# A change to a kernel

A Trainium2 kernel in Tile for eight cores. Each change is traced through the code before it is run; then its result is given, and at the end why.

## The inputs

From the reference program:

~~~python
kernel_name = 'mk_prb_d1_jaxref_r4_d312bd'
~~~

The reference program's inputs, by name, type and shape, before any split over the cores:

~~~text
L0_attn_x: bfloat16 [8, 1024, 256]
L0_attn_Wq: bfloat16 [256, 256]
L0_attn_Wk: bfloat16 [256, 256]
L0_attn_Wv: bfloat16 [256, 256]
L0_attn_Wo: bfloat16 [256, 256]
L0_ffn_col_emb: bfloat16 [16, 256]
L0_ffn_gate_w1: bfloat16 [256, 128]
L0_ffn_gate_b1: bfloat16 [128]
L0_ffn_gate_w2: bfloat16 [128, 16]
L0_ffn_gate_b2: bfloat16 [16]
L0_ffn_W_cols: bfloat16 [16, 256, 64]
L0_ffn_b_cols: bfloat16 [16, 64]
L0_ffn_proj_w: bfloat16 [1024, 256]
L0_ffn_proj_b: bfloat16 [256]
L0_ffn_ln_g: bfloat16 [256]
L0_ffn_ln_b: bfloat16 [256]
~~~

## The kernel

This version passes the check below. Lines that stand in the diff are not repeated here, as marked.

~~~python
import numpy as np
import concourse.bass as bass
from concourse import mybir
from concourse.libnrt import (
    PhysicalAddress,
    get_dma_mask_from_physical,
    logical_to_physical_core_id,
)
BF = mybir.dt.bfloat16
F32 = mybir.dt.float32
F16 = mybir.dt.float16
AF = mybir.ActivationFunctionType
OP = mybir.AluOpType
AX = mybir.AxisListType
ET = mybir.EngineType
SHIFT = 40.0
def input_shard_spec():
    return {"L0_attn_x": (("core_a", "core_b", "hbm"), None, None)}
def _rope_tables():
    inv = 1.0 / 10000.0 ** (np.arange(0, 16, 2, dtype=np.float64) / 16)
    ang = np.outer(np.arange(1024, dtype=np.float64), inv)
    full = np.concatenate([ang, ang], axis=1).T
    full = np.tile(full, (8, 1))
    return np.stack([np.cos(full), np.sin(full)], axis=1).astype(np.float16)
def _ident_rot():
    import ml_dtypes
    m = np.zeros((128, 256), np.float32)
    m[:, :128] = np.eye(128)
    for p in range(128):
        i = p % 16
        if i < 8:
            m[p + 8, 128 + p] = -1.0
        else:
# ... lines 34 to 67 stand in the diff
    out = outs[0]
    I = {k[3:]: v for k, v in ins.items()}
    x = I["attn_x"]
    cs_d = nc.inline_tensor(_rope_tables())
    ir_d = nc.inline_tensor(_ident_rot())
    mk_d = nc.inline_tensor(_masks())
# ... lines 74 to 80 stand in the diff
    ):
        def sb(shape, dt, name):
            return P1.tile(shape, dt, name=name)
        xs = sb([128, 8, 256], BF, "xs")
        xv = x[0].rearrange("(t p) d -> p t d", p=128)
        ir = sb([128, 256], BF, "ir")
        W = {n: sb([128, 2, 256], BF, n) for n in ("Wq", "Wk", "Wv", "Wo")}
        Wc = sb([128, 2, 16, 64], BF, "Wc")
        wcv = I["ffn_W_cols"][:, :, :].rearrange("c (k p) n -> k p c n", p=128)
        gw1 = sb([128, 2, 128], BF, "gw1")
# ... lines 91 to 97 stand in the diff
        pw = sb([128, 8, 256], BF, "pw")
        bcs = {n: sb([128, 256], BF, n) for n in ("proj_b", "ln_g", "ln_b")}
        def kp(n):
            return I[n][:, :].rearrange("(k p) d -> p k d", p=128)
        nc.scalar.dma_start(out=xs[:, 4:8, :], in_=xv[:, 4:8, :])
        nc.sync.dma_start(out=xs[:, 0:4, :], in_=xv[:, 0:4, :])
        nc.scalar.dma_start(out=ir[:], in_=ir_d[:, :])
        nc.sync.dma_start(out=W["Wk"][:], in_=kp("attn_Wk"))
        nc.gpsimd.dma_start(out=b1[:], in_=I["ffn_gate_b1"][:].unsqueeze(1))
        nc.gpsimd.dma_start(out=ce[:], in_=I["ffn_col_emb"][:, :])
        nc.gpsimd.dma_start(out=bc8[:], in_=I["ffn_b_cols"][:, :].rearrange("(j c) n -> j (c n)", c=2))
        nc.gpsimd.dma_start(out=mk[:], in_=mk_d[:, :])
        nc.sync.dma_start(out=W["Wq"][:], in_=kp("attn_Wq"))
        nc.sync.dma_start(out=gw1[:], in_=kp("ffn_gate_w1"))
        nc.sync.dma_start(out=Wc[:, 0], in_=wcv[0])
        nc.sync.dma_start(out=Wc[:, 1], in_=wcv[1])
        nc.sync.dma_start(out=cs[:], in_=cs_d[:, :, :])
        nc.sync.dma_start(out=W["Wv"][:], in_=kp("attn_Wv"))
        nc.sync.dma_start(out=W["Wo"][:], in_=kp("attn_Wo"))
        nc.sync.dma_start(out=gw2[:], in_=I["ffn_gate_w2"][:, :])
        nc.sync.dma_start(out=gb2[:], in_=I["ffn_gate_b2"][:].partition_broadcast(128))
        nc.sync.dma_start(out=pw[:], in_=I["ffn_proj_w"][:, :].rearrange("(j p) d -> p j d", p=128))
        for n in ("proj_b", "ln_g", "ln_b"):
# ... lines 121 to 129 stand in the diff
        nc.gpsimd.iota(rank16[:], pattern=[[-1, 16]], base=16, channel_multiplier=0, allow_small_or_imprecise_dtypes=True)
        st = sb([128, 8, 6], F32, "st")
        mv = sb([128, 8, 2], F32, "mv")
        rstd = sb([128, 8], F32, "rstd")
        xn = sb([128, 8, 256], BF, "xn")
        xnT = sb([128, 2, 1024], BF, "xnT")
        WT = {n: sb([128, 2, 2, 2, 128], BF, n + "T") for n in ("Wq", "Wk")}
        bcT = sb([128, 8], F32, "bcT")
# ... lines 138 to 155 stand in the diff
                for k in range(2):
                    nc.tensor.transpose(tp[:, k, t * 128:(t + 1) * 128], xn[:, 4 * hf + t, k * 128:(k + 1) * 128], ident)
            nc.vector.tensor_copy(out=xnT[:, :, 512 * hf:512 * hf + 512], in_=tp[:])
        def wt(n):
            ps = PB.tile([128, 2, 2, 256], F32, name="wps", tag="big")
            for ki in range(2):
                for do in range(2):
                    nc.tensor.matmul(ps[:, ki, do, :], W[n][:, do, ki * 128:(ki + 1) * 128], ir[:], start=(do == 0), stop=True, skip_group_check=True)
            nc.scalar.activation(WT[n][:].rearrange("p a b c d -> p (a b c d)"), ps[:].rearrange("p a b c -> p (a b c)"), AF.Copy)
        def half_mm(dst, w_of_k, c):
            for k in range(2):
                nc.tensor.matmul(dst, w_of_k(k), xnT[:, k, c * 512:(c + 1) * 512], start=(k == 0), stop=(k == 1))
        def rope(n, g, c):
            pa = PB.tile([128, 2, 512], F32, name="pa", tag="big")
            for r in range(2):
                half_mm(pa[:, r, :], lambda k: WT[n][:, k, g, r, :], c)
            t1 = P2.tile([128, 2, 512], BF, name="t1", tag="t1")
            cc = slice(c * 512, (c + 1) * 512)
            nc.vector.tensor_tensor(t1[:], pa[:], cs[:, :, cc], OP.mult)
            if n == "Wk":
                nc.vector.tensor_tensor(kT[:, g, cc], t1[:, 0, :], t1[:, 1, :], OP.add)
# ... lines 177 to 183 stand in the diff
            for c in range(2):
                half_mm(pc[:, c, :], lambda k: Wc[:, k, 2 * j:2 * j + 2, :].rearrange("p c n -> p (c n)"), c)
            nc.scalar.activation(ge[:, j, :], pc[:].rearrange("p a b -> p (a b)"), AF.Gelu, bias=bcT[:, j:j + 1])
        f = sb([128, 8, 256], F32, "f")
        xT = sb([128, 2, 1024], BF, "xT")
        chT = sb([128, 2, 2, 16], BF, "chT")
        L = sb([128, 8, 16], F32, "L")
        fs = sb([128, 8], F32, "fs")
        wts = sb([128, 8, 16], BF, "wts")
        wT = sb([16, 1024], BF, "wT")
        wbc = sb([128, 8, 1024], BF, "wbc")
        xpb = sb([128, 8, 256], BF, "xpb")
        xlb = sb([128, 8, 256], BF, "xlb")
        wd = nc.dram_tensor("w_bounce", [16, 1024], BF)
        VOT = sb([128, 2, 2, 256], BF, "VOT")
        sq = sb([16, 256], F32, "sq")
        ss = sb([16, 1], F32, "ss")
        rn = sb([16, 1], F32, "rn")
        c1 = sb([16, 256], F32, "c1")
# ... lines 203 to 240 stand in the diff
        gelu_col(1)
# ... lines 242 to 271 stand in the diff
            nc.vector.tensor_scalar(c1[:], ce[:], rn[:], None, OP.mult)
            nc.vector.tensor_reduce(out=sm[:], in_=c1[:], axis=AX.X, op=OP.add)
            nc.vector.tensor_scalar(sm[:], sm[:], 1.0 / 256, None, OP.mult)
            nc.vector.tensor_scalar(c1[:], c1[:], sm[:], None, OP.subtract)
            nc.vector.tensor_copy(out=hi[:, 0, :], in_=c1[:])
            nc.vector.tensor_tensor(hi[:, 1, :], c1[:], hi[:, 0, :], OP.subtract)
            tp = PM.tile([128, 2, 2, 16], BF, name="tpc", tag="misc")
            for k in range(2):
                for a in range(2):
                    nc.tensor.transpose(tp[:, k, a, :], hi[:, a, k * 128:(k + 1) * 128], ident[0:16, 0:16])
            nc.vector.tensor_copy(out=chT[:], in_=tp[:])
            nc.vector.tensor_scalar(fst[:], fst[:], 1e-12, None, OP.max)
# ... lines 284 to 296 stand in the diff
            for t in range(8):
                tt = slice(t * 128, (t + 1) * 128)
                for k in range(2):
                    nc.tensor.matmul(pg[:, t, 0:32], xT[:, k, tt], chT[:, k].rearrange("p a c -> p (a c)"), start=first, stop=True, skip_group_check=True)
                    first = False
                nc.tensor.matmul(pg[:, t, 32:48], hT[:, tt], gw2[:], start=False, stop=True, skip_group_check=True)
            gl = sb([128, 8, 16], F32, "gl")
            b3 = lambda a: a.unsqueeze(1).to_broadcast([128, 8, 16])
            pgs = sb([128, 8, 48], F32, "pgs")
            nc.vector.tensor_copy(out=pgs[:], in_=pg[:])
            nc.vector.tensor_tensor(gl[:], pgs[:, :, 32:48], b3(gb2[:]), OP.add)
            nc.vector.tensor_scalar(gl[:], gl[:], -80.0, None, OP.max)
            nc.scalar.activation(gl[:], gl[:], AF.Exp, scale=-1.0)
            nc.vector.tensor_scalar(gl[:], gl[:], 1.0, None, OP.add)
            nc.vector.reciprocal(out=gl[:], in_=gl[:])
            nc.vector.tensor_tensor(L[:], pgs[:, :, 0:16], pgs[:, :, 16:32], OP.add)
            b8 = lambda a: a.unsqueeze(2).to_broadcast([128, 8, 16])
            nc.vector.tensor_tensor(L[:], L[:], b8(fs[:]), OP.mult)
            nc.vector.tensor_tensor(L[:], L[:], gl[:], OP.add)
            mx = sb([128, 8], F32, "mx")
            nc.vector.tensor_reduce(out=mx[:], in_=L[:], axis=AX.X, op=OP.max)
            nc.vector.tensor_tensor(L[:], L[:], b8(mx[:]), OP.subtract)
            ex = sb([128, 8, 16], F32, "ex")
            nc.scalar.activation(ex[:], L[:], AF.Exp)
            se = sb([128, 8], F32, "se")
            nc.vector.tensor_reduce(out=se[:], in_=ex[:], axis=AX.X, op=OP.add)
            nc.vector.reciprocal(out=se[:], in_=se[:])
            eq = sb([128, 8, 16], F32, "eq")
            nc.vector.tensor_scalar(eq[:], L[:], 0.0, None, OP.is_ge)
            nc.vector.tensor_tensor(eq[:], eq[:], b3(rank16[:]), OP.mult)
            nc.vector.tensor_reduce(out=mx[:], in_=eq[:], axis=AX.X, op=OP.max)
            nc.vector.tensor_tensor(eq[:], eq[:], b8(mx[:]), OP.is_ge)
            nc.vector.tensor_tensor(wts[:], eq[:], b8(se[:]), OP.mult)
        def bg_w():
            tp = PM.tile([16, 1024], BF, name="tpw", tag="misc")
            for t in range(8):
                nc.tensor.transpose(tp[:, t * 128:(t + 1) * 128], wts[:, t, :], ident)
            nc.vector.tensor_copy(out=wT[:], in_=tp[:])
            nc.sync.dma_start(out=wd[:, :], in_=wT[:])
            for c2 in range(2):
                nc.sync.dma_start(
                    out=wbc[64 * c2:64 * c2 + 64],
# ... lines 339 to 377 stand in the diff
            for si, items in enumerate(u[6]):
                flat.append((u, si, items))
        avt = {}
        def do_scores(s):
# ... lines 382 to 484 stand in the diff
~~~

## The check

Each version is built for the chip and then run in the instruction-level simulator with its race detector on. The run must end, and the outputs must be finite and agree with the reference within bounds. A version can fail by a data race, a semaphore race, a deadlock, NaN or inf, wrong values, a read of memory that it has not written, or a refusal by the build. The simulator fills memory that was never written with NaN and refuses most reads of bytes that still belong to an earlier tile. Tile gives a tile its slot at its first write; tiles of one tag take their slots in the order in which the code first writes them, while other ready work may be reordered; a deadlock over slots is found when the kernel is built.

## Change 1, to the kernel above

~~~diff
--- before.py
+++ after.py
@@ -34,34 +34,26 @@
             m[p - 8, 128 + p] = 1.0
     return m.astype(ml_dtypes.bfloat16)
 def _masks():
-    m = np.zeros((128, 8), np.float32)
+    m = np.zeros((128, 4), np.float32)
     for p in range(128):
-        m[p, p // 16] = 1.0
+        m[p, (p // 16) % 4] = 1.0
     return m
 def _steps():
     units = []
     for g in range(2):
-        for mp in range(4):
-            steps = []
-            for kb in range(6):
-                qb0 = max(4, kb)
-                steps.append([(i, 0, 2 * mp + i, 1, kb, qb0, 8 - qb0) for i in range(2)])
-            steps.append([(i, o, 2 * mp + i, 1, kb, kb, 8 - kb) for i in range(2) for (o, kb) in ((0, 6), (256, 7))])
-            units.append(("A", g, 2 * mp, 2, 4, 4, steps))
+        for e in range(4):
+            steps = [[(0, e, 1, kb, max(4, kb), 8 - max(4, kb))] for kb in range(6)]
+            steps.append([(0, e, 1, 6, 6, 2), (256, e, 1, 7, 7, 1)])
+            units.append(("A", g, e, 1, 4, 4, steps))
     for g in range(2):
-        for mp in range(4):
-            steps = [
-                [(i, 256 * kb, 2 * mp + i, 1, kb, 2, 2) for i in range(2) for kb in range(2)],
-                [(i, o, 2 * mp + i, 1, kb, kb, 4 - kb) for i in range(2) for (o, kb) in ((0, 2), (256, 3))],
-            ]
-            units.append(("B", g, 2 * mp, 2, 2, 2, steps))
+        for e in range(4):
+            steps = [[(0, e, 1, 0, 2, 2), (256, e, 1, 1, 2, 2)], [(0, e, 1, 2, 2, 2), (256, e, 1, 3, 3, 1)]]
+            units.append(("B", g, e, 1, 2, 2, steps))
     for g in range(2):
-        for mq in range(2):
-            steps = [[(i, 256 * kb, 4 * mq + 2 * i, 2, kb, 1, 1) for i in range(2) for kb in range(2)]]
-            units.append(("C", g, 4 * mq, 4, 1, 1, steps))
+        for e in (0, 2):
+            units.append(("C", g, e, 2, 1, 1, [[(0, e, 2, 0, 1, 1), (256, e, 2, 1, 1, 1)]]))
     for g in range(2):
-        steps = [[(i, 0, 4 * i, 4, 0, 0, 1) for i in range(2)]]
-        units.append(("D", g, 0, 8, 0, 1, steps))
+        units.append(("D", g, 0, 4, 0, 1, [[(0, 0, 4, 0, 0, 1)]]))
     return units
 def kernel(tc, ins, outs):
     nc = tc.nc
@@ -74,7 +66,7 @@
     with (
         tc.sbuf_pool(name="cst", bufs=1) as P1,
         tc.sbuf_pool(name="wk", bufs=2) as P2,
-        tc.sbuf_pool(name="pp", bufs=4) as PP,
+        tc.sbuf_pool(name="pp", bufs=6) as PP,
         tc.psum_pool(name="big", bufs=3) as PB,
         tc.psum_pool(name="av", bufs=1) as PA,
         tc.psum_pool(name="misc", bufs=1) as PM,
@@ -91,7 +83,7 @@
         b1 = sb([128, 1], BF, "b1")
         bc8 = sb([8, 128], BF, "bc8")
         cs = sb([128, 2, 1024], F16, "cs")
-        mk = sb([128, 8], F32, "mk")
+        mk = sb([128, 4], F32, "mk")
         gw2 = sb([128, 16], BF, "gw2")
         ce = sb([16, 256], BF, "ce")
         gb2 = sb([128, 16], BF, "gb2")
@@ -121,9 +113,9 @@
             nc.sync.dma_start(out=bcs[n][:], in_=I["ffn_" + n][:].partition_broadcast(128))
         ident = ir[:, 0:128]
         eps = sb([128, 1], F32, "eps")
-        nc.gpsimd.memset(eps[:], 1e-5)
+        nc.vector.memset(eps[:], 1e-5)
         wz = sb([128, 512], BF, "wz")
-        nc.gpsimd.memset(wz[:], 0.0)
+        nc.vector.memset(wz[:], 0.0)
         va = sb([128, 8, 16, 17], BF, "va")
         nc.gpsimd.memset(va[:, :, :, 16:17], 1.0)
         rank16 = sb([128, 16], F32, "rank16")
@@ -138,18 +130,21 @@
         hT = sb([128, 1024], BF, "hT")
         ge = sb([128, 8, 1024], BF, "ge")
         kT = sb([128, 2, 1024], BF, "kT")
-        qm = sb([128, 2, 8, 1024], BF, "qm")
-        def stats(t):
-            nc.vector.bn_stats(out=st[:, t, :], in_=xs[:, t, :])
-            nc.vector.bn_aggr(out=mv[:, t, :], in_=st[:, t, :])
+        qm = sb([128, 2, 4, 1024], BF, "qm")
+        junk = sb([128, 256], F32, "junk")
+        sums = sb([128, 2, 3], F32, "sums")
+        nmr = sb([128, 8], F32, "nmr")
+        def act_stats(t):
+            i = t - 5
+            nc.scalar.activation(junk[:], xs[:, t, :], AF.Square, accum_out=sums[:, 1, i:i + 1])
+            nc.scalar.activation(junk[:], xs[:, t, :], AF.Identity, accum_out=sums[:, 0, i:i + 1])
         def sqrt_var(hf):
             ts = slice(4 * hf, 4 * hf + 4)
             nc.scalar.activation(rstd[:, ts], mv[:, ts, 1], AF.Sqrt, bias=eps[:])
-        def norm(hf):
-            ts = slice(4 * hf, 4 * hf + 4)
-            nc.vector.reciprocal(out=rstd[:, ts], in_=rstd[:, ts])
-            for t in range(4 * hf, 4 * hf + 4):
-                nc.vector.tensor_scalar(xn[:, t, :], xs[:, t, :], mv[:, t, 0:1], rstd[:, t:t + 1], OP.subtract, OP.mult)
+        def norm(t):
+            nc.vector.tensor_scalar(xn[:, t, :], xs[:, t, :], mv[:, t, 0:1], rstd[:, t:t + 1], OP.subtract, OP.mult)
+        def norm_act(t):
+            nc.scalar.activation(xn[:, t, :], xs[:, t, :], AF.Identity, bias=nmr[:, t:t + 1], scale=rstd[:, t:t + 1])
         def xn_tr(hf, pool, tag):
             tp = pool.tile([128, 2, 512], BF, name="tp", tag=tag)
             for t in range(4):
@@ -177,7 +172,7 @@
             else:
                 qr = P2.tile([128, 512], BF, name="qr", tag="qr")
                 nc.vector.tensor_tensor(qr[:], t1[:, 0, :], t1[:, 1, :], OP.add)
-                for m in range(8):
+                for m in range(4):
                     nc.vector.tensor_scalar(qm[:, g, m, cc], qr[:], mk[:, m:m + 1], None, OP.mult)
         def gelu_col(j):
             pc = PB.tile([128, 2, 512], F32, name="pc", tag="big")
@@ -203,38 +198,59 @@
         sm = sb([16, 1], F32, "sm")
         hi = sb([16, 2, 256], BF, "hi")
         fst = sb([128, 8], F32, "fst")
+        def bg_v(t2):
+            pv = PM.tile([128, 2, 256], F32, name="pv", tag="misc")
+            for t in range(2):
+                tt = 2 * t2 + t
+                for k in range(2):
+                    nc.tensor.matmul(pv[:, t, :], xnT[:, k, tt * 128:(tt + 1) * 128], VOT[:, 0, k, :], start=(t == 0 and k == 0), stop=True, skip_group_check=True)
+            nc.vector.tensor_copy(out=va[:, 2 * t2:2 * t2 + 2, :, 0:16], in_=pv[:].rearrange("p t (h d) -> p t h d", d=16))
         pro = tc.manual_schedule(engines={ET.PE, ET.Activation, ET.DVE})
         pro.__enter__()
         nc.scalar.preload_act_table_set("sqrt_and_others")
         wp = PB.tile([128, 2, 512], F32, name="wp", tag="big")
         for i in range(8):
             nc.tensor.matmul(wp[:, i % 2, :], wz[:, 0:128], wz[:], start=True, stop=True)
-        for t in range(4):
-            stats(t)
+        for t in range(5):
+            nc.vector.bn_stats(out=st[:, t, :], in_=xs[:, t, :])
+            if t:
+                nc.vector.bn_aggr(out=mv[:, t - 1, :], in_=st[:, t - 1, :])
+        nc.vector.bn_aggr(out=mv[:, 4, :], in_=st[:, 4, :])
+        act_stats(5)
+        act_stats(6)
         sqrt_var(0)
-        stats(4)
-        norm(0)
-        for t in range(5, 8):
-            stats(t)
+        act_stats(7)
         wt("Wk")
+        nc.vector.reciprocal(out=rstd[:, 0:4], in_=rstd[:, 0:4])
+        for t in range(3):
+            norm(t)
+        nc.vector.tensor_scalar(mv[:, 5:8, 0], sums[:, 0, :], 1.0 / 256, None, OP.mult)
+        norm(3)
+        msq = sb([128, 3], F32, "msq")
+        nc.vector.tensor_tensor(msq[:], mv[:, 5:8, 0], mv[:, 5:8, 0], OP.mult)
+        nc.vector.scalar_tensor_tensor(mv[:, 5:8, 1], sums[:, 1, :], 1.0 / 256, msq[:], OP.mult, OP.subtract)
+        sqrt_var(1)
+        nc.vector.reciprocal(out=rstd[:, 4:8], in_=rstd[:, 4:8])
+        nc.vector.scalar_tensor_tensor(nmr[:, 6:8], mv[:, 6:8, 0], -1.0, rstd[:, 6:8], OP.mult, OP.mult)
+        norm(4)
+        norm(5)
+        norm_act(6)
+        norm_act(7)
         xn_tr(0, PM, "misc")
-        sqrt_var(1)
-        norm(1)
         wt("Wq")
-        half_mm0 = PB.tile([128, 2, 512], F32, name="hps", tag="big")
-        hps = half_mm0
+        hps = PB.tile([128, 2, 512], F32, name="hps", tag="big")
         half_mm(hps[:, 0, :], lambda k: gw1[:, k, :], 0)
         xn_tr(1, PA, "av")
-        nc.vector.tensor_tensor(fst[:], rstd[:], rstd[:], OP.mult)
-        nc.vector.tensor_tensor(fst[:], fst[:], mv[:, :, 1], OP.mult)
-        nc.vector.tensor_tensor(sq[:], ce[:], ce[:], OP.mult)
-        nc.vector.tensor_reduce(out=ss[:], in_=sq[:], axis=AX.X, op=OP.add)
-        nc.scalar.activation(fst[:], fst[:], AF.Sqrt, scale=256.0)
-        nc.scalar.activation(rn[:], ss[:], AF.Sqrt)
         pt = PM.tile([128, 8], BF, name="pt", tag="misc")
         nc.tensor.transpose(pt[:], bc8[:], ident[0:8, 0:8])
         nc.vector.tensor_copy(out=bcT[:], in_=pt[:])
         half_mm(hps[:, 1, :], lambda k: gw1[:, k, :], 1)
+        nc.vector.tensor_tensor(fst[:], rstd[:], rstd[:], OP.mult)
+        nc.vector.tensor_tensor(sq[:], ce[:], ce[:], OP.mult)
+        nc.vector.tensor_tensor(fst[:], fst[:], mv[:, :, 1], OP.mult)
+        nc.vector.tensor_reduce(out=ss[:], in_=sq[:], axis=AX.X, op=OP.add)
+        nc.scalar.activation(fst[:], fst[:], AF.Sqrt, scale=256.0)
+        nc.scalar.activation(rn[:], ss[:], AF.Sqrt)
         nc.scalar.activation(hT[:], hps[:].rearrange("p a b -> p (a b)"), AF.Gelu, bias=b1[:])
         gelu_col(0)
         rope("Wk", 0, 0)
@@ -242,30 +258,21 @@
         rope("Wq", 0, 1)
         for j in range(2, 8):
             gelu_col(j)
+            if j == 4:
+                rope("Wk", 0, 1)
             if j == 5:
-                rope("Wk", 0, 1)
+                vo = PM.tile([128, 2, 2, 2, 128], BF, name="vo", tag="misc")
+                for a, n in enumerate(("Wv", "Wo")):
+                    for ki in range(2):
+                        for do in range(2):
+                            nc.tensor.transpose(vo[:, a, ki, do, :], W[n][:, do, ki * 128:(ki + 1) * 128], ident)
+                nc.vector.tensor_copy(out=VOT[:].rearrange("p a b c -> p (a b c)"), in_=vo[:].rearrange("p a b c d -> p (a b c d)"))
+            if j == 6:
+                bg_v(0)
         pre = nc.scalar.preload_act_table_set("natural_log_exp_and_others")
         pro.__exit__(None, None, None)
         aft = tc.issue_after(pre.ins)
         aft.__enter__()
-        vo = PM.tile([128, 2, 2, 2, 128], BF, name="vo", tag="misc")
-        for a, n in enumerate(("Wv", "Wo")):
-            for ki in range(2):
-                for do in range(2):
-                    nc.tensor.transpose(vo[:, a, ki, do, :], W[n][:, do, ki * 128:(ki + 1) * 128], ident)
-        nc.vector.tensor_copy(out=VOT[:].rearrange("p a b c -> p (a b c)"), in_=vo[:].rearrange("p a b c d -> p (a b c d)"))
-        def bg_v(t2):
-            def run():
-                pv = PM.tile([128, 2, 256], F32, name="pv", tag="misc")
-                for t in range(2):
-                    tt = 2 * t2 + t
-                    for k in range(2):
-                        nc.tensor.matmul(pv[:, t, :], xnT[:, k, tt * 128:(tt + 1) * 128], VOT[:, 0, k, :], start=(t == 0 and k == 0), stop=True, skip_group_check=True)
-                nc.vector.tensor_copy(out=va[:, 2 * t2:2 * t2 + 2, :, 0:16], in_=pv[:].rearrange("p t (h d) -> p t h d", d=16))
-            return run
-        def bg_rope(n, g, c):
-            return lambda: rope(n, g, c)
-        bg_v(0)()
         def bg_ce():
             nc.vector.tensor_scalar(rn[:], rn[:], 1e-12, None, OP.max)
             nc.vector.reciprocal(out=rn[:], in_=rn[:])
@@ -284,13 +291,11 @@
             nc.vector.reciprocal(out=fst[:], in_=fst[:])
             nc.vector.tensor_tensor(fs[:], fst[:], rstd[:], OP.mult)
         def bg_x(hf):
-            def run():
-                tp = PM.tile([128, 2, 512], BF, name="tp2", tag="misc")
-                for t in range(4):
-                    for k in range(2):
-                        nc.tensor.transpose(tp[:, k, t * 128:(t + 1) * 128], xs[:, 4 * hf + t, k * 128:(k + 1) * 128], ident)
-                nc.vector.tensor_copy(out=xT[:, :, 512 * hf:512 * hf + 512], in_=tp[:])
-            return run
+            tp = PM.tile([128, 2, 512], BF, name="tp2", tag="misc")
+            for t in range(4):
+                for k in range(2):
+                    nc.tensor.transpose(tp[:, k, t * 128:(t + 1) * 128], xs[:, 4 * hf + t, k * 128:(k + 1) * 128], ident)
+            nc.vector.tensor_copy(out=xT[:, :, 512 * hf:512 * hf + 512], in_=tp[:])
         def bg_gate():
             pg = PM.tile([128, 8, 48], F32, name="pg", tag="misc")
             first = True
@@ -339,39 +344,27 @@
                     in_=wd[:, :].rearrange("(j c) t -> c j t", c=2)[c2].partition_broadcast(64),
                 )
         def bg_comb(j):
-            def run():
-                nc.vector.tensor_tensor(ge[:, j, :], ge[:, j, :], wbc[:, j, :], OP.mult)
-            return run
+            nc.vector.tensor_tensor(ge[:, j, :], ge[:, j, :], wbc[:, j, :], OP.mult)
         def bg_pre(t):
-            def run():
-                nc.gpsimd.tensor_tensor(xpb[:, t, :], xn[:, t, :], bcs["proj_b"][:], OP.add)
-                nc.gpsimd.tensor_tensor(xlb[:, t, :], xs[:, t, :], bcs["ln_b"][:], OP.add)
-            return run
+            nc.gpsimd.tensor_tensor(xpb[:, t, :], xn[:, t, :], bcs["proj_b"][:], OP.add)
+            nc.gpsimd.tensor_tensor(xlb[:, t, :], xs[:, t, :], bcs["ln_b"][:], OP.add)
         def bg_y(t):
-            def run():
-                py = PM.tile([128, 256], F32, name="py", tag="misc")
-                for j in range(8):
-                    nc.tensor.matmul(py[:], ge[:, j, t * 128:(t + 1) * 128], pw[:, j, :], start=(j == 0), stop=(j == 7))
-                y = P2.tile([128, 256], F32, name="y", tag="y")
-                nc.vector.tensor_tensor(y[:], py[:], xpb[:, t, :], OP.add)
-                s6 = P2.tile([128, 6], F32, name="s6", tag="s6")
-                m2 = P2.tile([128, 2], F32, name="m2", tag="m2")
-                r2 = P2.tile([128, 1], F32, name="r2", tag="r2")
-                nc.vector.bn_stats(out=s6[:], in_=y[:])
-                nc.vector.bn_aggr(out=m2[:], in_=s6[:])
-                nc.scalar.activation(r2[:], m2[:, 1:2], AF.Ln, bias=eps[:])
-                nc.scalar.activation(r2[:], r2[:], AF.Exp, scale=-0.5)
-                z = P2.tile([128, 256], BF, name="z", tag="z")
-                nc.vector.tensor_scalar(z[:], y[:], m2[:, 0:1], r2[:], OP.subtract, OP.mult)
-                nc.vector.tensor_tensor(z[:], z[:], bcs["ln_g"][:], OP.mult)
-                nc.vector.tensor_tensor(f[:, t, :], z[:], xlb[:, t, :], OP.add)
-            return run
-        bg = [bg_v(1), bg_x(0), bg_v(2), bg_x(1), bg_v(3), bg_ce, bg_gate, bg_w]
-        bg += [bg_rope("Wk", 1, 0), bg_rope("Wq", 1, 1), bg_rope("Wk", 1, 1)]
-        bg += [bg_pre(t) for t in range(8)]
-        bg += [bg_comb(j) for j in range(8)]
-        bg += [bg_rope("Wq", 0, 0), bg_rope("Wq", 1, 0)]
-        bg += [bg_y(t) for t in (4, 5, 6, 7, 2, 3, 1, 0)]
+            py = PM.tile([128, 256], F32, name="py", tag="misc")
+            for j in range(8):
+                nc.tensor.matmul(py[:], ge[:, j, t * 128:(t + 1) * 128], pw[:, j, :], start=(j == 0), stop=(j == 7))
+            y = P2.tile([128, 256], F32, name="y", tag="y")
+            nc.vector.tensor_tensor(y[:], py[:], xpb[:, t, :], OP.add)
+            s6 = P2.tile([128, 6], F32, name="s6", tag="s6")
+            m2 = P2.tile([128, 2], F32, name="m2", tag="m2")
+            r2 = P2.tile([128, 1], F32, name="r2", tag="r2")
+            nc.vector.bn_stats(out=s6[:], in_=y[:])
+            nc.vector.bn_aggr(out=m2[:], in_=s6[:])
+            nc.scalar.activation(r2[:], m2[:, 1:2], AF.Ln, bias=eps[:])
+            nc.scalar.activation(r2[:], r2[:], AF.Exp, scale=-0.5)
+            z = P2.tile([128, 256], BF, name="z", tag="z")
+            nc.vector.tensor_scalar(z[:], y[:], m2[:, 0:1], r2[:], OP.subtract, OP.mult)
+            nc.vector.tensor_tensor(z[:], z[:], bcs["ln_g"][:], OP.mult)
+            nc.vector.tensor_tensor(f[:, t, :], z[:], xlb[:, t, :], OP.add)
         o = sb([128, 8, 256], BF, "o")
         flat = []
         for u in _steps():
@@ -382,103 +375,140 @@
             (name, g, _, _, _, _, _), si, items = flat[s]
             sc = PB.tile([128, 2, 512], F32, name="sc", tag="big")
             P = PP.tile([128, 2, 512], BF, name="P", tag="P")
-            started = set()
-            for (i, off, m0, nh, kb, qb0, nqb) in items:
-                nc.tensor.matmul(
-                    sc[:, i, off:off + 128 * nqb * nh],
-                    kT[:, g, kb * 128:(kb + 1) * 128],
-                    qm[:, g, m0:m0 + nh, qb0 * 128:(qb0 + nqb) * 128],
-                    start=(i not in started), stop=True, skip_group_check=True,
-                )
-                started.add(i)
-            w = max(off + 128 * nqb * nh for (_, off, _, nh, _, _, nqb) in items)
+            for n, (off, e0, ne, kb, qb0, nqb) in enumerate(items):
+                for i in range(2):
+                    pr = slice(64 * i, 64 * i + 64)
+                    nc.tensor.matmul(
+                        sc[:, i, off:off + 128 * nqb * ne],
+                        kT[pr, g, kb * 128:(kb + 1) * 128],
+                        qm[pr, g, e0:e0 + ne, qb0 * 128:(qb0 + nqb) * 128],
+                        start=(n == 0), stop=True, skip_group_check=True,
+                    )
+            w = max(off + 128 * nqb * ne for (off, e0, ne, kb, qb0, nqb) in items)
             nc.scalar.activation(P[:, :, 0:w], sc[:, :, 0:w], AF.Exp, bias=-SHIFT, scale=0.25)
-            for off, nh in sorted({(off, nh) for (i, off, m0, nh, kb, qb0, nqb) in items if kb == qb0}):
-                blk = P[:, :, off:off + 128 * nh].rearrange("p b (h q) -> p b h q", h=nh)
-                nc.gpsimd.affine_select(blk, blk, pattern=[[0, 2], [0, nh], [1, 128]], compare_op=OP.is_ge, fill=0.0, base=0, channel_multiplier=-1)
+            for (off, e0, ne, kb, qb0, nqb) in items:
+                if kb == qb0:
+                    blk = P[:, :, off:off + 128 * ne].rearrange("p b (h q) -> p b h q", h=ne)
+                    nc.gpsimd.affine_select(blk, blk, pattern=[[0, 2], [0, ne], [1, 128]], compare_op=OP.is_ge, fill=0.0, base=0, channel_multiplier=-1)
             return P
         def do_av(s, P):
-            (name, g, mb, ns, base, nq, steps), si, items = flat[s]
+            (name, g, eb, ns, base, nq, steps), si, items = flat[s]
             if si == 0:
-                avt["t"] = PA.tile([128, nq, ns, 17], F32, name="avp", tag="av")
+                avt["t"] = PA.tile([128, nq, 2, ns, 17], F32, name="avp", tag="av")
             av = avt["t"]
             first = si == 0
-            for (i, off, m0, nh, kb, qb0, nqb) in items:
-                for hh in range(nh):
-                    for b in range(nqb):
-                        c0 = off + 128 * (hh * nqb + b)
-                        nc.tensor.matmul(
-                            av[:, qb0 + b - base, m0 + hh - mb, :],
-                            P[:, i, c0:c0 + 128],
-                            va[:, kb, 8 * g + m0 + hh, :],
-                            start=first, stop=True, skip_group_check=True,
-                        )
-                        first = False
+            for (off, e0, ne, kb, qb0, nqb) in items:
+                for i in range(2):
+                    for hh in range(ne):
+                        for b in range(nqb):
+                            c0 = off + 128 * (hh * nqb + b)
+                            nc.tensor.matmul(
+                                av[:, qb0 + b - base, i, e0 + hh - eb, :],
+                                P[:, i, c0:c0 + 128],
+                                va[:, kb, 8 * g + 4 * i + e0 + hh, :],
+                                start=first, stop=True, skip_group_check=True,
+                            )
+                            first = False
             if si == len(steps) - 1:
-                rec = P2.tile([128, nq, ns], F32, name="rec", tag="rec")
-                nc.vector.reciprocal(out=rec[:], in_=av[:, :, :, 16])
-                c0 = 128 * g + 16 * mb
-                dst = o[:, base:base + nq, c0:c0 + 16 * ns].rearrange("p t (h d) -> p t h d", d=16)
-                nc.vector.tensor_tensor(dst, av[:, :, :, 0:16], rec[:].unsqueeze(3).to_broadcast([128, nq, ns, 16]), OP.mult)
-        def finish(n, t):
-            def run():
-                tp = PM.tile([128, 2, 128], BF, name="tpo", tag="misc")
+                rec = P2.tile([128, nq, 2, ns], F32, name="rec", tag="rec")
+                nc.vector.reciprocal(out=rec[:], in_=av[:, :, :, :, 16])
+                dst = o[:, base:base + nq, 128 * g:128 * g + 128].rearrange("p t (i e d) -> p t i e d", i=2, d=16)[:, :, :, eb:eb + ns, :]
+                for q in range(nq if ns > 1 else 1):
+                    qs = slice(q, q + 1) if ns > 1 else slice(0, nq)
+                    if ns > 1:
+                        nc.vector.tensor_tensor(dst[:, 0], av[:, 0, :, :, 0:16], rec[:, 0].unsqueeze(3).to_broadcast([128, 2, ns, 16]), OP.mult)
+                    else:
+                        nc.vector.tensor_tensor(dst[:, :, :, 0], av[:, :, :, 0, 0:16], rec[:, :, :, 0].unsqueeze(3).to_broadcast([128, nq, 2, 16]), OP.mult)
+        PIECES = {"A0": (4, 5), "A1": (6, 7), "B": (2, 3), "C": (1,), "D": (0,)}
+        ovw = out[:, :, :].rearrange("r (t p) d -> p t r d", p=128)
+        land = {n: sb([128, len(ts), 8, 256], BF, "land" + n) for n, ts in PIECES.items()}
+        resp = {n: sb([128, len(ts), 256], BF, "res" + n) for n, ts in PIECES.items()}
+        oTt = {}
+        def fin1(n, pool=PM, tag="misc"):
+            ts = PIECES[n]
+            tp = pool.tile([128, len(ts), 2, 128], BF, name="tpo", tag=tag)
+            for i, t in enumerate(ts):
                 for k in range(2):
-                    nc.tensor.transpose(tp[:, k, :], o[:, t, k * 128:(k + 1) * 128], ident)
-                oT = P2.tile([128, 2, 128], BF, name="oT", tag="oT")
-                nc.vector.tensor_copy(out=oT[:], in_=tp[:])
-                po = PM.tile([128, 256], F32, name="po", tag="misc")
+                    nc.tensor.transpose(tp[:, i, k, :], o[:, t, k * 128:(k + 1) * 128], ident)
+            oTt[n] = P2.tile([128, len(ts), 2, 128], BF, name="oT", tag="oT")
+            nc.vector.tensor_copy(out=oTt[n][:], in_=tp[:])
+        def fin2(n, pool=PM, tag="misc"):
+            ts = PIECES[n]
+            po = pool.tile([128, len(ts), 256], F32, name="po", tag=tag)
+            for i in range(len(ts)):
                 for k in range(2):
-                    nc.tensor.matmul(po[:], oT[:, k, :], VOT[:, 1, k, :], start=(k == 0), stop=(k == 1))
-                nc.vector.tensor_tensor(resp[n][:, t - fin[n][0], :], po[:], f[:, t, :], OP.add)
-            return run
-        fin = {"A": [4, 5, 6, 7], "B": [2, 3], "C": [1], "D": [0]}
-        ovw = out[:, :, :].rearrange("r (t p) d -> r p t d", p=128)
-        land = {n: sb([128, 8, len(fin[n]), 256], BF, "land" + n) for n in fin}
-        resp = {n: sb([128, len(fin[n]), 256], BF, "res" + n) for n in fin}
-        def send(cc, sem, n):
-            ts = slice(fin[n][0], fin[n][-1] + 1)
-            def go():
-                for arm in tc.SwitchCoreId([ET.Pool, ET.SP]):
-                    rank = arm.logical % 8
-                    base = arm.logical - rank
-                    def phys(r):
-                        return logical_to_physical_core_id(base + r, arm.node_id_4, trn_type="TRN2")
-                    def mask(r):
-                        return get_dma_mask_from_physical(phys(r), phys(0))
-                    if rank != 0:
-                        pa = PhysicalAddress.from_phys(phys(0), node_id=arm.node_id_4)
-                        cc.remote_dma(
-                            land[n][:, rank], resp[n][:],
-                            remote_sem=sem, pid=pa.pnc, routing_id=pa.rid, dma_engine_mask=mask(rank),
-                        )
-                    else:
-                        cc.wait_entry_barrier(synchronizes=[land[n][:]])
-                        cnt = sum(bin(mask(r)).count("1") for r in range(1, 8))
-                        cc.wait_inc(sem, cnt, acquire=[land[n][:]])
-                        nc.sync.dma_start(out=ovw[0][:, ts, :], in_=resp[n][:])
-                        for r in range(1, 8):
-                            nc.sync.dma_start(out=ovw[r][:, ts, :], in_=land[n][:, r])
-            return go
-        LAG = 2
+                    nc.tensor.matmul(po[:, i, :], oTt[n][:, i, k, :], VOT[:, 1, k, :], start=(i == 0 and k == 0), stop=True, skip_group_check=True)
+            nc.vector.tensor_tensor(resp[n][:], po[:], f[:, ts[0]:ts[-1] + 1, :], OP.add)
+        def send(n):
+            ts = PIECES[n]
+            sem = cc.sems[list(PIECES).index(n)]
+            nc.sync.dma_start(out=ovw[:, ts[0]:ts[-1] + 1, 0, :], in_=resp[n][:])
+            for arm in tc.SwitchCoreId([ET.Pool, ET.SP]):
+                rank = arm.logical % 8
+                base = arm.logical - rank
+                def phys(r):
+                    return logical_to_physical_core_id(base + r, arm.node_id_4, trn_type="TRN2")
+                def mask(r):
+                    return get_dma_mask_from_physical(phys(r), phys(0))
+                if rank != 0:
+                    pa = PhysicalAddress.from_phys(phys(0), node_id=arm.node_id_4)
+                    cc.remote_dma(
+                        land[n][:, :, rank, :], resp[n][:],
+                        remote_sem=sem, pid=pa.pnc, routing_id=pa.rid, dma_engine_mask=mask(rank),
+                    )
+                else:
+                    cc.wait_entry_barrier(synchronizes=[land[n][:]])
+                    cnt = sum(bin(mask(r)).count("1") for r in range(1, 8))
+                    cc.wait_inc(sem, cnt, acquire=[land[n][:]])
+                    for i, t in enumerate(ts):
+                        nc.sync.dma_start(out=ovw[:, t, 1:8, :], in_=land[n][:, i, 1:8, :])
+        slots = {}
+        def at(b, fn, *args):
+            slots.setdefault(b, []).append((fn, args))
+        at(0, bg_v, 1)
+        at(1, bg_v, 2)
+        at(2, bg_v, 3)
+        at(3, bg_x, 0)
+        at(4, bg_x, 1)
+        at(5, bg_ce)
+        at(6, bg_gate)
+        at(7, rope, "Wk", 1, 0)
+        at(8, rope, "Wq", 1, 1)
+        at(9, bg_w)
+        at(10, rope, "Wk", 1, 1)
+        for t in range(8):
+            at(2 + t, bg_pre, t)
+        for j in range(8):
+            at(11 + j // 2, bg_comb, j)
+        for i, t in enumerate((4, 5, 6, 7, 2, 3, 1, 0)):
+            at(16 + i, bg_y, t)
+        at(24, rope, "Wq", 0, 0)
+        at(25, rope, "Wq", 1, 0)
+        at(30, fin1, "A0")
+        at(31, fin2, "A0")
+        at(31, send, "A0")
+        at(32, fin1, "A1")
+        at(33, fin2, "A1")
+        at(33, send, "A1")
+        at(38, fin1, "B")
+        at(39, fin2, "B")
+        at(39, send, "B")
+        at(40, fin1, "C", PB, "big")
+        at(41, fin2, "C", PB, "big")
+        at(41, send, "C")
+        at(42, fin1, "D", PB, "big")
+        at(43, fin2, "D", PB, "big")
+        at(43, send, "D")
         pend = []
-        ns_total = len(flat)
-        last_of = {}
-        for s, (u, si, items) in enumerate(flat):
-            last_of[u[0]] = s
-        with tc.collective(replica_groups=[list(range(8))], shared_outs=[land[n][:] for n in "ABCD"], sems=4) as cc:
-            for s in range(ns_total + LAG):
-                if s < ns_total:
-                    pend.append(do_scores(s))
-                if s >= LAG:
-                    r = s - LAG
-                    do_av(r, pend[r])
-                    for i, n in enumerate("ABCD"):
-                        if last_of[n] == r:
-                            bg += [finish(n, t) for t in fin[n]]
-                            bg.append(send(cc, cc.sems[i], n))
-                if bg:
-                    bg.pop(0)()
-            while bg:
-                bg.pop(0)()
+        N = len(flat)
+        with tc.collective(replica_groups=[list(range(8))], shared_outs=[land[n][:] for n in PIECES], sems=len(PIECES)) as cc, tc.manual_schedule(engines={ET.PE}):
+            for b in range(max(slots) + 1):
+                for s in (2 * b, 2 * b + 1):
+                    if s < N:
+                        pend.append(do_scores(s))
+                for s in (2 * b - 3, 2 * b - 2):
+                    if 0 <= s < N:
+                        do_av(s, pend[s])
+                for fn, args in slots.get(b, ()):
+                    fn(*args)
         aft.__exit__(None, None, None)
~~~

### Trace

1. Diff, in order.
 - `_masks` gives 4 columns with `(p // 16) % 4`, `_steps` gives one-sided items `(off, e0, ne, kb, qb0, nqb)`, and `PP` has 6 buffers.
 - `mk` is `[128, 4]`. The `eps` and `wz` memsets move to VectorE. `qm` shrinks to 4 masks. `junk`, `sums` and `nmr` are new.
 - Statistics of x tiles 5 to 7 move to ScalarE, and norms of tiles 6 and 7 too.
 - The prologue is reordered, and `vo` and `bg_v(0)` move into it.
 - The closures become plain functions.
 - Scores use 64-partition operands, `av` gains an axis of 2, and the output pieces become five with five semaphores. `land` is reordered, and a table `slots` places the background work under PE manual order.

2. Masks and heads. `qm[pr, g, e0:e0+ne, ...]` with `pr = slice(64 * i, 64 * i + 64)`. Partition 64i+16e+d belongs to head 4i+e of group g, and mask e keeps exactly those 16 rows in each half. The contraction over 64 rows is therefore head 4i+e. The value side reads `va[:, kb, 8 * g + 4 * i + e0 + hh, :]`, the same head. The rope loop `for m in range(4)` writes all four masks.

3. Do the two row halves write one PSUM bank? The Trainium skill's PSUM page says that different row tiles may not write one bank at the same time. `sc` is `[128, 2, 512]` F32, so `sc[:, 0]` and `sc[:, 1]` are one 2 KiB bank each, and row half i writes only `sc[:, i, ...]`. Reuse of the slot lies behind the ScalarE exp that reads both halves. No two row tiles meet in a bank.

4. Accumulation flags and coverage of `sc`. `start=(n == 0)` is given once per bank i; item 1 lands at columns with clear bits and overwrites.
 - A, kb=0: columns 0–511, w=512. kb=5: qb0=5, nqb=3, w=384. Last step: 0–255 and 256–383, w=384.
 - B step 0: 0–255 and 256–511. Step 1: w=384.
 - C: 2×128 at 0 and at 256, w=512. D: 4×128, w=512.
 
 The exp reads `0:w`, all of it written. The causal mask goes to items with `kb == qb0`: A 4 to 7, B 2 and 3, C 1, D 0, each over the first 128·ne columns. With ne=1 that is the diagonal block; with ne above 1, nqb is 1, so each head's block is diagonal.

5. `do_av` indices. `c0 = off + 128 * (hh * nqb + b)` matches the layout (head, query). The target is `av[:, qb0 + b - base, i, e0 + hh - eb, :]`. For A kb=7: index 3, i, 0. For C, e=2: index 0, i, 0 and 1. For D: 0 to 3. The largest tile is 4·2·17·4 = 544 bytes, one bank. One start per unit clears the bank, and each element's first write then overwrites.
 
 Normalisation: with ns=1, `dst[:, :, :, 0]` is [128, nq, 2, 16], as are the av view and the broadcast of rec. With ns above 1, nq is 1 and all are [128, 2, ns, 16]. Only av is in PSUM, so the one-PSUM-input rule holds.

6. Statistics. `act_stats(5)` writes `sums[:, 1, 0]` and `sums[:, 0, 0]`; 6 and 7 fill columns 1 and 2. Mean = sum/256, and the variance is `sums[:, 1, :] * 1/256 - msq`, in F32. Tiles 0 to 4 get bn_aggr: the loop does 0 to 3, and the line after it does 4. `sqrt_var(1)` reads `mv[:, 4:8, 1]`, all written. `nmr` is formed for 6:8 and read only at 6 and 7: -mean·rstd, so scale·x+bias is right. The sqrt set holding Square and Identity is consistent with the ScalarE page's filler functions; the accumulator output goes to F32.

7. Can the fixed order of PE, ACT and DVE in the prologue block? ACT: stats 5, 6, sqrt_var(0), stats 7, Wk copy, sqrt_var(1), norm_act 6 and 7, Wq copy. sqrt_var(0) needs bn_aggr 3, which DVE issues before any ACT product that it waits on. DVE's mean of 5:8 needs stats 7, ahead of the Wk copy. sqrt_var(1) needs DVE's msq chain, earlier than the reciprocal that needs sqrt_var(1). norm_act needs `nmr`, issued before norm(4). PE does wt("Wk") before xn_tr(0), so the ACT copy has its input. No cycle here.
 
 Slots of "big": wp, Wk, Wq, then hps in wp's slot, pc0 in Wk's, pa in Wq's; each release precedes its successor in every queue's order. "misc": tp, pt, vo, pv, each followed at once by its DVE copy. "av" holds the xn_tr(1) tile, released by its copy.

8. Are values ready in program order? VOT is written at j == 5, `bg_v(0)` runs at j == 6, and bg_v(1) to (3) at blocks 0 to 2. av step 2 (kb=2) is in block 2, step 4 in block 3, step 6 (kb 6, 7) in block 4: each later than its writer. Group 1 of A starts at s=28, block 14; its ropes are at 7, 8 and 10. B starts at s=56, block 28; `rope("Wq", 0, 0)` is at 24 and the group-1 one at 25. The gate (6) precedes bg_w (9), comb (11 to 14) and y (16 to 23); bg_pre ends at block 9.

9. Ends of pieces. N = 56+16+4+2 = 78. do_av(55) falls in block 29, and fin1 A0 is at 30. do_av(71) is in block 37, B at 38. do_av(75) is in block 39, C at 40. do_av(77) is in block 40, D at 42. `range(max(slots) + 1)` runs to 43, so none is dropped. f is complete by block 23.

10. P buffers: before do_av(2b-3), scores 2b-3 to 2b+1 are alive, five of six. Under PE order, each sc waits only for an earlier exp, and each new av tile for the old unit's DVE product, whose PE inputs are earlier. With slots taken in first-write order, no wait points forward. `po` is [128, 2, 256] F32, one bank; `start=(i == 0 and k == 0)` leaves the second tile's columns clear, so they overwrite first and then add. fin1 and fin2 for C and D use "big", within its size.

11. Exchange. `land` is [128, tiles, 8, 256]; rank r writes `land[n][:, :, rank, :]`, shape equal to resp, stepping inside a partition only. Five pieces take five distinct semaphores, and rank 0 waits for the sum of mask bits with `acquire=[land[n][:]]` before it reads slices 1:8. Slice 0 is never read. The stores are [128, 7, 256] on both sides.
 
 Does `nc.sync.dma_start(out=ovw[:, ts[0]:ts[-1] + 1, 0, :], ...)`, now on every rank, harm rank 0? Other ranks write row 0 of their own `out`. If `out` were one shared tensor they would collide, but the remote copy into rank 0's SBUF points to separate tensors. The declaration is not printed.

12. Space: `qm` drops by 16 KiB per partition; two more P buffers add 4 KiB and junk 1 KiB; land and resp keep their totals. No growth.

13. Weighing: no fault was found. The riskiest new access is the pair of 64-row matmuls running beside each other, closed by `sc[:, i, off:off+128 * nqb * ne]`, one bank per half. The remaining doubt is the unconditional store to row 0 and the builder's treatment of manual PE order inside the collective. The forecast is a pass.

Verdict before the run: it passes the check (chance of passing: 82 in 100).

### Result

The version was refused by the build.

~~~text
AssertionError: expected contiguous dims after the partition dim: ap=[[4096, 128], [2048, 2], [1, 256]]
~~~

## Trying a fix

The message, which names no call, wants the dims after the partition dim contiguous and shows [[4096, 128], [2048, 2], [1, 256]]. For a two-tile piece `land` is [128, 2, 8, 256]: a partition row is 2·8·256 = 4096 elements, a tile step is 8·256 = 2048, and `land[n][:, :, rank, :]` takes two runs of 256. That is the destination of `cc.remote_dma`; the change set this off by moving the rank axis inside the tile axis, although step 11 accepted the slice. C and D have one tile and one run. A repair has to make each rank's piece one run of len(ts)·256 elements while keeping five pieces and one send each. Ordering `land` as rank, tile, column does so; the local stores must then index `[:, 1:8, i, :]`. The source `resp[n][:]` is contiguous already.

~~~diff
--- before.py
+++ after.py
@@ -422,5 +422,5 @@
         PIECES = {"A0": (4, 5), "A1": (6, 7), "B": (2, 3), "C": (1,), "D": (0,)}
         ovw = out[:, :, :].rearrange("r (t p) d -> p t r d", p=128)
-        land = {n: sb([128, len(ts), 8, 256], BF, "land" + n) for n, ts in PIECES.items()}
+        land = {n: sb([128, 8, len(ts), 256], BF, "land" + n) for n, ts in PIECES.items()}
         resp = {n: sb([128, len(ts), 256], BF, "res" + n) for n, ts in PIECES.items()}
         oTt = {}
@@ -454,5 +454,5 @@
                     pa = PhysicalAddress.from_phys(phys(0), node_id=arm.node_id_4)
                     cc.remote_dma(
-                        land[n][:, :, rank, :], resp[n][:],
+                        land[n][:, rank], resp[n][:],
                         remote_sem=sem, pid=pa.pnc, routing_id=pa.rid, dma_engine_mask=mask(rank),
                     )
@@ -462,5 +462,5 @@
                     cc.wait_inc(sem, cnt, acquire=[land[n][:]])
                     for i, t in enumerate(ts):
-                        nc.sync.dma_start(out=ovw[:, t, 1:8, :], in_=land[n][:, i, 1:8, :])
+                        nc.sync.dma_start(out=ovw[:, t, 1:8, :], in_=land[n][:, 1:8, i, :])
         slots = {}
         def at(b, fn, *args):
~~~

The remote destination becomes [[4096, 128], [256, 2], [1, 256]], 512 contiguous elements, equal in shape to `resp`. Each store still moves [128, 7, 256] on both sides, now with a step of 512 or 256 inside the partition, and space is unchanged. The strided local read is an ordinary DMA. What remains is what the refusal may have hidden: the store to row 0 on every rank, the manual PE order inside the collective, and the 64-row matmuls. A pass is more likely than not. Chance of passing: 77 in 100.

The patched version passed the check.

The pass confirms that the remote slice in the new dim order meets the build's rule and that the strided local read is accepted, and the row-0 store and manual PE order raised no complaint in the same run; the patched version was not run on a chip. The patch cures the fault for the check. It keeps the five pieces and gives up only the contiguous local read of a two-tile piece. No other printed place needs mending.

## Why change 1 failed

The rule that decides the case comes from the message: the operand that the build checks must be contiguous after the partition dim. Before the change `land` was `[128, 8, len(fin[n]), 256]` and was sent to as `land[n][:, rank]`. With the rank outside the tiles, all tiles of one rank's piece formed one run, and that order protected the remote write.

On a chip. The build refuses this version, so no program exists and nothing reaches a chip.

The trace in hindsight. Step 11 went wrong. It quoted `land[n][:, :, rank, :]` and closed it with "shape equal to resp, stepping inside a partition only". Equal shape was taken as enough for a remote destination, and the strides were never written down. Fixing the third of four dims leaves a gap of 1792 elements between the tiles' runs. The diff reversed these two dims, and step 1 recorded "`land` is reordered" without asking what the earlier order had ensured. Rank 0's own reads, `land[n][:, i, 1:8, :]`, were contiguous; the gap lay on the remote side.

Step 10 also said too much with "each sc waits only for an earlier exp": `pa` of the ropes shares the tag "big", so an `sc` may wait for VectorE's read of `pa` instead. That did not decide the result.

Steps 11 and 13 also doubted the row-0 store on every rank, and step 13 the manual PE order inside the collective. The patched version keeps both and passes, so neither was a fault for the check.

To carry over. When a change reorders the dims of a buffer that a `remote_dma` writes, write out the step and count of each dim of the sliced operand: here everything after the partition dim had to be one contiguous run, and a matching shape did not ensure it.
